# A change to a kernel

A Trainium2 kernel in Tile for eight cores. Each change is traced through the code before it is run; then its result is given, and at the end why.

## The inputs

From the reference program:

~~~python
kernel_name = 'mk_recurrent_d1_jaxref_r8_fd75f4'
~~~

The reference program's inputs, by name, type and shape, before any split over the cores:

~~~text
L0_attn_hidden: bfloat16 [2, 1024, 128]
L0_attn_norm1_w: bfloat16 [128]
L0_attn_norm2_w: bfloat16 [128]
L0_attn_g_wq: bfloat16 [128, 128]
L0_attn_g_kv_down: bfloat16 [128, 32]
L0_attn_g_k_up: bfloat16 [32, 32]
L0_attn_g_v_up: bfloat16 [32, 32]
L0_attn_g_wo: bfloat16 [128, 128]
L0_attn_l_wq: bfloat16 [128, 128]
L0_attn_l_wk: bfloat16 [128, 32]
L0_attn_l_wv: bfloat16 [128, 32]
L0_attn_l_wo: bfloat16 [128, 128]
L0_ffn_router_weight: bfloat16 [8, 128]
L0_ffn_router_bias: bfloat16 [8]
L0_ffn_gate_up_proj: bfloat16 [8, 512, 128]
L0_ffn_gate_up_proj_bias: bfloat16 [8, 512]
L0_ffn_down_proj: bfloat16 [8, 128, 256]
L0_ffn_down_proj_bias: bfloat16 [8, 128]
~~~

## The kernel

This version passes the check below.

~~~python
import numpy as np
import ml_dtypes
import concourse.bass as bass
from concourse import mybir
F32 = mybir.dt.float32
I32 = mybir.dt.int32
BF = mybir.dt.bfloat16
AF = mybir.ActivationFunctionType
ALU = mybir.AluOpType
AX = mybir.AxisListType
CORES = ("core_a", "core_b", "hbm")
G4 = ("core_b", "hbm")
GROUPS = [list(range(8))]
def input_shard_spec():
    return {
        "L0_attn_hidden": ("core_a", None, None),
        "L0_attn_g_wq": (None, G4),
        "L0_attn_g_k_up": (None, G4),
        "L0_attn_g_v_up": (None, G4),
        "L0_ffn_gate_up_proj": (CORES, None, None),
        "L0_ffn_gate_up_proj_bias": (CORES, None),
        "L0_ffn_down_proj": (CORES, None, None),
    }
def _rope_table(pos, base):
    inv = 1.0 / base ** (np.arange(0, 8, 2, dtype=np.float32) / np.float32(8))
    ang = pos[:, None].astype(np.float32) * inv[None, :].astype(np.float32)
    c, s = np.cos(ang), np.sin(ang)
    C = np.repeat(c, 2, axis=1)
    S = np.stack([-s, s], axis=-1).reshape(len(pos), 8)
    return np.stack([C, S], axis=1).astype(np.float32)
def _tables():
    g = _rope_table(np.arange(1024), 1000000.0).reshape(8, 128, 2, 8).transpose(1, 0, 2, 3)
    l = _rope_table(np.arange(288), 10000.0).reshape(3, 96, 2, 8).transpose(1, 0, 2, 3)
    cons = np.zeros((128, 176), np.float32)
    cons[:, :128] = g.reshape(128, 128)
    cons[:96, 128:] = l.reshape(96, 48)
    per = np.zeros((8, 128, 336), ml_dtypes.bfloat16)
    flags = np.zeros((8, 128, 8), np.float32)
    for c in range(8):
        b, j = divmod(c, 4)
        flags[c, :, 4 * b:4 * b + 4] = 1.0
        for kt, (q0, w) in enumerate(QW):
            kk = 96 * kt + np.arange(96)[:, None]
            qq = q0 + np.arange(w)[None, :]
            d = qq - kk
            m = (d >= 0) & (d < 32)
            if j == 0:
                m &= kk >= 32
            per[c, :96, QOFF[kt]:QOFF[kt] + w] = m
    per[:, :, 320:336] = flags.view(ml_dtypes.bfloat16)
    return cons, per
QW = ((32, 96), (96, 128), (192, 96))
QOFF = (0, 96, 224)
SCALE = float(1 / np.sqrt(8))
PMAX = float(7.0 * (1.0 + np.tanh(0.851 * 7.0)))
LATE = 5
BOUND_G = 16.0
BOUND_L = 16.0
def kernel(tc, ins, outs):
    nc = tc.nc
    cons_np, per_np = _tables()
    dr = dict(cons=nc.inline_tensor(cons_np, name="ropec"), per=nc.inline_tensor(per_np, name="percore"))
    with tc.sbuf_pool(name="sb", bufs=1) as sb, tc.sbuf_pool(name="wk", bufs=2) as wk, \
            tc.psum_pool(name="ps", bufs=1) as ps:
        aw = sb.tile([128, 8, 768], BF, name="aw")
        got = sb.tile([32, 8, 288], BF, name="got")
        ao = sb.tile([128, 8, 256], BF, name="ao")
        with tc.manual_schedule():
            with tc.collective(replica_groups=GROUPS, shared_outs=[aw[:], got[:], ao[0:64], ao[64:128]], sems=4) as cc:
                _body(tc, nc, ins, outs[0], dr, sb, wk, ps, cc, aw, got, ao)
def _body(tc, nc, ins, out, dr, sb, wk, ps, cc, aw, got, ao):
    V, A, T, P = nc.vector, nc.scalar, nc.tensor, nc.gpsimd
    x = ins["L0_attn_hidden"][0]
    r_w, r_a, *r_o = cc.sems
    def S_(dt=F32, n=1024):
        return ps.tile([128, n], dt, name="s", tag="s", bufs=2)
    def F_(dt=F32, n=512):
        return ps.tile([128, n], dt, name="f", tag="f", bufs=3)
    def tl(shape, dt, name):
        return sb.tile(shape, dt, name=name)
    def fill(eng, ap, val):
        two = np.array([val, val], ml_dtypes.bfloat16).view(np.float32)[0]
        eng.memset(ap.bitcast(F32), float(two))
    xa = tl([128, 8, 128], BF, "xa")
    xr = x.rearrange("(t p) d -> p t d", p=128)
    n1 = tl([128, 1], BF, "n1")
    wg = tl([128, 64], BF, "wg")
    kvu = tl([32, 16], BF, "kvu")
    cons = tl([128, 176], F32, "cons")
    nc.sync.dma_start(out=xa[:, 0:4], in_=xr[:, 0:4])
    nc.scalar.dma_start(out=n1[:], in_=ins["L0_attn_norm1_w"][:].unsqueeze(1))
    nc.sync.dma_start(out=wg[:, 32:64], in_=ins["L0_attn_g_kv_down"][:, :])
    nc.scalar.dma_start(out=wg[:, 0:32], in_=ins["L0_attn_g_wq"][:, :])
    nc.sync.dma_start(out=kvu[:, 0:8], in_=ins["L0_attn_g_k_up"][:, :])
    nc.scalar.dma_start(out=kvu[:, 8:16], in_=ins["L0_attn_g_v_up"][:, :])
    nc.sync.dma_start(out=xa[:, 4:8], in_=xr[:, 4:8])
    nc.sync.dma_start(out=cons[:], in_=dr["cons"][:, :])
    tabg = cons[:, 0:128].rearrange("p (t c d) -> p t c d", t=8, c=2)
    tabl = cons[0:96, 128:176].rearrange("p (t c d) -> p t c d", t=3, c=2)
    we = tl([128, 4, 128], BF, "we")
    wd = tl([128, 256], BF, "wd")
    gub = tl([128, 4], BF, "gub")
    nc.sync.dma_start(out=we[:], in_=ins["L0_ffn_gate_up_proj"][0].rearrange("(c p) d -> p c d", p=128))
    nc.sync.dma_start(out=gub[:], in_=ins["L0_ffn_gate_up_proj_bias"][0].rearrange("(c p) -> p c", p=128))
    nc.sync.dma_start(out=wd[:], in_=ins["L0_ffn_down_proj"][0])
    pid = nc.sync.partition_id()
    j = pid % 4
    xf = tl([128, 2, 128], BF, "xf")
    nc.sync.dma_start(out=xf[:], in_=x[bass.ds(j * 256, 256), :].rearrange("(p t) d -> p t d", t=2))
    xh = tl([32, 128], BF, "xh")
    nc.sync.dma_start(out=xh[:], in_=x[bass.ds((j * 256 + 992) % 1024, 32), :])
    rw = tl([8, 128], BF, "rw")
    nc.sync.dma_start(out=rw[:], in_=ins["L0_ffn_router_weight"][:, :])
    rb = tl([1, 8], BF, "rb")
    nc.sync.dma_start(out=rb[:], in_=ins["L0_ffn_router_bias"][:].unsqueeze(0))
    db = tl([8, 128], BF, "db")
    nc.sync.dma_start(out=db[:], in_=ins["L0_ffn_down_proj_bias"][:, :])
    per = tl([128, 336], BF, "per")
    nc.sync.dma_start(out=per[:], in_=dr["per"][bass.ds(pid, 1)].rearrange("o p f -> p (o f)"))
    flg = per[0:32, 320:336].bitcast(F32)
    wo4 = tl([32, 4, 128], BF, "wo4")
    nc.sync.dma_start(out=wo4[:], in_=ins["L0_attn_g_wo"].rearrange("(g p) d -> p g d", p=32))
    n2 = tl([128, 1], BF, "n2")
    nc.sync.dma_start(out=n2[:], in_=ins["L0_attn_norm2_w"][:].unsqueeze(1))
    wl = tl([128, 192], BF, "wl")
    nc.sync.dma_start(out=wl[:, 0:128], in_=ins["L0_attn_l_wq"][:, :])
    nc.sync.dma_start(out=wl[:, 128:160], in_=ins["L0_attn_l_wk"][:, :])
    nc.sync.dma_start(out=wl[:, 160:192], in_=ins["L0_attn_l_wv"][:, :])
    wo2 = tl([128, 128], BF, "wo2")
    nc.sync.dma_start(out=wo2[:], in_=ins["L0_attn_l_wo"][:, :])
    onec = tl([128, 1], BF, "onec")
    V.memset(onec[:], 1.0)
    scr = tl([128, 2], F32, "scr")
    A.activation(scr[:, 0:1], onec[:], AF.Sqrt)
    wm = tl([128, 512], BF, "wm")
    fill(V, wm[:], 0.0)
    eye = tl([128, 128], BF, "eye")
    fill(P, eye[:], 0.0)
    P.affine_select(out=eye[:], in_=eye[:], compare_op=ALU.not_equal, fill=1.0, base=0,
                    pattern=[[-1, 128]], channel_multiplier=1)
    cen = tl([128, 128], BF, "cen")
    V.tensor_scalar(cen[:], eye[:], -1.0 / 128, None, op0=ALU.add)
    zq = tl([128, 8, 4, 32], BF, "zq")
    zk = tl([128, 8, 4, 32], BF, "zk")
    va = tl([128, 8, 16], BF, "va")
    fill(V, zq[:].rearrange("p t h d -> p (t h d)"), 0.0)
    fill(V, zk[:].rearrange("p t h d -> p (t h d)"), 0.0)
    fill(P, va[:].rearrange("p t d -> p (t d)"), 1.0)
    cm = tl([128, 128], BF, "cm")
    fill(P, cm[:], 0.0)
    P.affine_select(out=cm[:], in_=cm[:], compare_op=ALU.is_ge, fill=-30000.0, base=0,
                    pattern=[[1, 128]], channel_multiplier=-1)
    kz = tl([128, 4, 1024], BF, "kz")
    eyef = tl([128, 128], F32, "eyef")
    P.tensor_copy(eyef[:], eye[:])
    one = tl([1, 128], BF, "one")
    P.memset(one[:], 1.0)
    mine = tl([32, 8, 288], BF, "mine")
    P.memset(mine[:, :, 0:32], 0.0)
    w2 = tl([128, 352], BF, "w2")
    n2f = tl([128, 1], F32, "n2f")
    wo8 = tl([32, 8, 128], BF, "wo8")
    zl = tl([96, 3, 4, 4, 32], BF, "zl")
    zlk = tl([96, 3, 4, 32], BF, "zlk")
    vl = tl([96, 3, 4, 160], BF, "vl")
    ol = tl([96, 160], BF, "ol")
    vl40 = vl[:].rearrange("p t g (i s) -> p t g i s", s=40)
    ol40 = ol[:].rearrange("p (i s) -> p i s", s=40)
    fill(P, zl[:].rearrange("p t i g d -> p (t i g d)"), 0.0)
    fill(P, zlk[:].rearrange("p t g d -> p (t g d)"), 0.0)
    fill(P, ol[:], 0.0)
    P.memset(ol40[:, :, 0:8], 1.0)
    fill(P, vl[:].rearrange("p t g c -> p (t g c)"), 0.0)
    acc = ps.tile([128, 512], F32, name="acc")
    def warm(n, w=512):
        for _ in range(n):
            T.matmul(acc[:, 0:w], lhsT=wm[:, 0:128], rhs=wm[:, 0:w], start=True, stop=True)
    def newton(y, u, p, n):
        it = wk.tile([128, 64], I32, name="rs_i")[0:p, 0:n]
        t1 = wk.tile([128, 64], F32, name="rs_t")[0:p, 0:n]
        V.tensor_single_scalar(it, u.bitcast(I32), 1, op=ALU.arith_shift_right)
        yield
        V.tensor_scalar(it, it, -1.0, float(0x5F3759DF), op0=ALU.mult, op1=ALU.add)
        yield
        y0 = it.bitcast(F32)
        for k in range(2):
            V.tensor_tensor(t1, y0, y0, op=ALU.mult)
            yield
            V.scalar_tensor_tensor(t1, t1, -0.5, u, op0=ALU.mult, op1=ALU.mult)
            yield
            V.scalar_tensor_tensor(y, t1, 1.5, y0, op0=ALU.add, op1=ALU.mult)
            yield
            y0 = y
    warm(4)
    mn = tl([128, 128], BF, "mn")
    V.tensor_scalar(mn[:], cen[:], n1[:], None, op0=ALU.mult)
    pw = F_()
    T.matmul(pw[0:32, 64:192], lhsT=wg[:, 32:64], rhs=mn[:], start=True, stop=True)
    T.matmul(pw[:, 0:32], lhsT=mn[:], rhs=wg[:, 0:32], start=True, stop=True)
    kdT = tl([32, 128], BF, "kdT")
    A.copy(kdT[:], pw[0:32, 64:192])
    w1 = tl([128, 88], BF, "w1")
    xT = tl([128, 1024], BF, "xT")
    qT = tl([128, 1024], BF, "qT")
    kT = tl([128, 1024], BF, "kT")
    st = tl([128, 11, 6], F32, "st")
    mv = tl([128, 11, 2], F32, "mv")
    uu = tl([128, 8, 6], F32, "uu")
    t5 = tl([128, 8], F32, "t5")
    rr = tl([128, 8, 6], F32, "rr")
    uo = tl([128, 3], F32, "uo")
    ro = tl([128, 3], F32, "ro")
    nm = tl([128, 3], F32, "nm")
    P.memset(uo[:], 1.0)
    sq = tl([128, 8, 40], F32, "sq")
    ra = tl([128, 8, 40], F32, "ra")
    rb_ = tl([128, 8, 40], F32, "rb_")
    ms = tl([128, 8, 5], F32, "ms")
    H = (slice(0, 4), slice(4, 8))
    qk4 = lambda ap: ap.rearrange("p t (h d) -> p t h d", d=8)
    tb = lambda hf, c: tabg[:, H[hf], c].unsqueeze(2).to_broadcast([128, 4, 5, 8])
    def xt_front(hf):
        p = F_(BF, 1024)
        for t in range(4):
            T.transpose(p[:, t * 128:(t + 1) * 128], xa[:, 4 * hf + t], eye[:])
        return p
    def stats(hf):
        for t in range(4 * hf, 4 * hf + 4):
            V.bn_stats(st[:, t], xa[:, t])
        for t in range(4 * hf, 4 * hf + 4):
            V.bn_aggr(mv[:, t], st[:, t])
    ppv = [S_()[:, 0:512].rearrange("p (t c) -> p t c", t=4) for _ in range(2)]
    def proj(hf):
        for t in range(4):
            T.matmul(ppv[hf][:, t, 0:88], lhsT=xT[:, (4 * hf + t) * 128:(4 * hf + t + 1) * 128], rhs=w1[:],
                     start=True, stop=True)
        A.activation(sq[:, H[hf]], ppv[hf][:, :, 0:40], AF.Square)
    p0 = xt_front(0)
    A.copy(xT[:, 0:512], p0[:, 0:512])
    stats(0)
    T.matmul(pw[:, 32:48], lhsT=kdT[:], rhs=kvu[:], start=True, stop=True)
    sw_in = pw[:, 0:40].rearrange("p (c two) -> p c two", two=2)
    sw_out = w1[:, 40:80].rearrange("p (c two) -> p c two", two=2)
    V.tensor_copy(sw_out[:, :, 0], sw_in[:, :, 1])
    V.tensor_copy(sw_out[:, :, 1], sw_in[:, :, 0])
    V.tensor_copy(w1[:, 0:40], pw[:, 0:40])
    V.tensor_copy(w1[:, 80:88], pw[:, 40:48])
    proj(0)
    p1 = xt_front(1)
    A.copy(xT[:, 512:1024], p1[:, 0:512])
    stats(1)
    proj(1)
    wc = tl([128, 4, 128], BF, "wc")
    P.tensor_tensor(wc[:], we[:], we[:, :, 0:1].to_broadcast([128, 4, 128]), op=ALU.subtract)
    P.tensor_copy(wc[:, 0:2, 0:1], gub[:, 0:2].unsqueeze(2))
    P.tensor_scalar(wc[:, 2:4, 0:1], gub[:, 2:4].unsqueeze(2), 1.0, None, op0=ALU.add)
    fill(P, kz[:].rearrange("p h n -> p (h n)"), 0.0)
    mw = tl([128, 768], BF, "mw")
    pe = F_(BF, 1024)
    for c in range(2):
        T.transpose(pe[:, 512 + c * 128:512 + (c + 1) * 128], wd[:, c * 128:(c + 1) * 128], eye[:])
    for c in range(4):
        T.transpose(pe[:, c * 128:(c + 1) * 128], wc[:, c], eye[:])
    V.tensor_reduce(ms[:, H[0]], qk4(sq[:, H[0]]), axis=AX.X, op=ALU.add)
    V.tensor_tensor(qk4(ra[:, H[0]]), qk4(ppv[0][:, :, 0:40]), tb(0, 0), op=ALU.mult)
    V.tensor_scalar(uu[:, :, 5], mv[:, 0:8, 1], 1.0 + 1e-6, 1e-11, op0=ALU.mult, op1=ALU.add)
    V.tensor_reduce(ms[:, H[1]], qk4(sq[:, H[1]]), axis=AX.X, op=ALU.add)
    V.tensor_scalar(t5[:], uu[:, :, 5], 1e-6, None, op0=ALU.mult)
    V.tensor_tensor(qk4(rb_[:, H[0]]), qk4(ppv[0][:, :, 40:80]), tb(0, 1), op=ALU.mult)
    V.scalar_tensor_tensor(uu[:, :, 0:5], ms[:], 0.125, t5[:].unsqueeze(2).to_broadcast([128, 8, 5]),
                           op0=ALU.mult, op1=ALU.add)
    P.tensor_tensor(ra[:, H[0]], ra[:, H[0]], rb_[:, H[0]], op=ALU.add)
    A.activation(rr[:], uu[:], AF.Sqrt)
    A.activation(scr[:, 1:2], onec[:], AF.Exp)
    A.copy(mw[:], pe[:, 0:768])
    inc_w = cc.remote_dma_broadcast_einops(aw[:], mw[:], remote_sem=r_w, repeat="R p f -> S p R f")
    V.tensor_tensor(qk4(ra[:, H[1]]), qk4(ppv[1][:, :, 0:40]), tb(1, 0), op=ALU.mult)
    rf = rr[:].rearrange("p t c -> p (t c)")
    V.reciprocal(rf, rf)
    okg = tl([128, 8, 5], F32, "okg")
    okb = tl([128, 40], BF, "okb")
    flagi = tl([1, 2], I32, "flagi")
    P.tensor_tensor(okg[:], rr[:, :, 0:5], rr[:, :, 0:5], op=ALU.mult)
    P.tensor_tensor(okg[:], okg[:], ms[:], op=ALU.mult)
    def norm_k(hf):
        V.tensor_tensor(zk[:, H[hf], :, 0:8], ra[:, H[hf], 32:40].unsqueeze(2).to_broadcast([128, 4, 4, 8]),
                        rr[:, H[hf], 4:5].unsqueeze(3).to_broadcast([128, 4, 4, 8]), op=ALU.mult)
    def norm_q(hf, eng=V):
        eng.tensor_tensor(zq[:, H[hf], :, 0:8], qk4(ra[:, H[hf]])[:, :, 0:4],
                          rr[:, H[hf], 0:4].unsqueeze(3).to_broadcast([128, 4, 4, 8]), op=ALU.mult)
    def norm_v(hf):
        V.tensor_tensor(va[:, H[hf], 0:8], ppv[hf][:, :, 80:88],
                        rr[:, H[hf], 5:6].to_broadcast([128, 4, 8]), op=ALU.mult)
    def turn(hf, z):
        pk = F_(BF, 1024)
        for t in range(4):
            T.transpose(pk[:, t * 128:(t + 1) * 128], z[:, 4 * hf + t].rearrange("p h d -> p (h d)"), eye[:])
        return pk
    norm_k(0)
    pk = turn(0, zk)
    norm_q(0)
    pq = turn(0, zq)
    A.copy(kT[:, 0:512], pk[:, 0:512])
    norm_v(0)
    for t in range(2):
        V.bn_stats(st[:, 8 + t], xf[:, t])
    V.bn_stats(st[0:32, 10], xh[:])
    V.tensor_copy(qT[:, 0:512], pq[:, 0:512])
    V.tensor_tensor(qk4(rb_[:, H[1]]), qk4(ppv[1][:, :, 40:80]), tb(1, 1), op=ALU.mult)
    norm_v(1)
    V.tensor_tensor(ra[:, H[1]], ra[:, H[1]], rb_[:, H[1]], op=ALU.add)
    norm_k(1)
    norm_q(1)
    xn = tl([128, 3, 128], F32, "xn")
    for t in range(2):
        V.bn_aggr(mv[:, 8 + t], st[:, 8 + t])
    V.bn_aggr(mv[0:32, 10], st[0:32, 10])
    V.tensor_scalar(uo[:, 0:2], mv[:, 8:10, 1], 1e-5, None, op0=ALU.add)
    V.tensor_scalar(uo[0:32, 2:3], mv[0:32, 10:11, 1], 1e-5, None, op0=ALU.add)
    for _ in newton(ro[:], uo[:], 128, 3):
        pass
    for t in range(2):
        V.tensor_scalar(xn[:, t], xf[:, t], mv[:, 8 + t, 0:1], ro[:, t:t + 1],
                        op0=ALU.subtract, op1=ALU.mult)
    V.tensor_scalar(xn[0:32, 2], xh[:], mv[0:32, 10, 0:1], ro[0:32, 2:3], op0=ALU.subtract, op1=ALU.mult)
    def prep1():
        pk, pq = turn(1, zk), turn(1, zq)
        yield
        V.tensor_copy(kT[:, 512:1024], pk[:, 0:512])
        V.tensor_copy(qT[:, 512:1024], pq[:, 0:512])
        for h in range(4):
            nc.sync.dma_start(out=kz[32 * h:32 * h + 32, h], in_=kT[32 * h:32 * h + 32, :])
        yield
    xnT = tl([128, 288], BF, "xnT")
    xnF = tl([128, 256], BF, "xnF")
    xnTf = tl([128, 288], F32, "xnTf")
    rwT = tl([128, 8], F32, "rwT")
    top = tl([128, 2, 8], F32, "top")
    cw = tl([128, 2, 8], F32, "cw")
    ew = tl([128, 2, 8], F32, "ew")
    nmx = tl([128, 2], F32, "nmx")
    ssum = tl([128, 2], F32, "ssum")
    cwh = tl([128, 2, 8], F32, "cwh")
    cwb = tl([128, 2, 8], BF, "cwb")
    cT = tl([8, 256], BF, "cT")
    y = tl([128, 2, 128], F32, "y")
    hT = tl([128, 8, 2, 256], BF, "hT")
    gg = tl([128, 2, 128], F32, "gg")
    def own():
        prw = F_(BF, 1024)
        T.transpose(prw[:, 0:8], rw[:], eye[0:8, 0:8])
        pxn = F_()
        T.transpose(pxn[:, 0:32], xn[0:32, 2], eyef[0:32, 0:32])
        for t in range(2):
            T.transpose(pxn[:, 32 + t * 128:160 + t * 128], xn[:, t], eyef[:])
        yield
        V.tensor_copy(rwT[:], prw[:, 0:8])
        V.tensor_copy(xnTf[:], pxn[:, 0:288])
        V.tensor_copy(xnF[:], xnTf[:, 32:288])
        P.memset(xnF[0:1, :], 1.0)
        P.tensor_copy(xnT[:, 0:32], xnTf[:, 0:32])
        P.tensor_copy(xnT[:, 32:288].rearrange("d (p t) -> d t p", t=2),
                      xnTf[:, 32:288].rearrange("d (t p) -> d t p", t=2))
        yield
        plg = F_()
        for t in range(2):
            T.matmul(plg[:, t * 8:t * 8 + 8], lhsT=xnTf[:, 32 + t * 128:160 + t * 128], rhs=rwT[:],
                     start=True, stop=False)
            T.matmul(plg[:, t * 8:t * 8 + 8], lhsT=one[0:1, :], rhs=rb[:], start=False, stop=True)
        for t in range(2):
            V.max(top[:, t], plg[:, t * 8:t * 8 + 8])
        V.tensor_single_scalar(okb[:], okg[:].rearrange("p t c -> p (t c)"), BOUND_G, op=ALU.is_le)
        P.tensor_scalar(nmx[:], top[:, :, 0], -1.0, None, op0=ALU.mult)
        yield
        for t in range(2):
            A.activation(ew[:, t], plg[:, t * 8:t * 8 + 8], AF.Exp, bias=nmx[:, t:t + 1])
        yield
        for t in range(2):
            V.scalar_tensor_tensor(cw[:, t], plg[:, t * 8:t * 8 + 8], top[:, t, 3:4], ew[:, t],
                                   op0=ALU.is_ge, op1=ALU.mult)
        V.tensor_reduce(ssum[:], cw[:], axis=AX.X, op=ALU.add)
        V.reciprocal(ssum[:], ssum[:])
        V.tensor_tensor(cwb[:], cw[:], ssum[:].unsqueeze(2).to_broadcast([128, 2, 8]), op=ALU.mult)
        V.tensor_scalar(ssum[:], ssum[:], 0.5, None, op0=ALU.mult)
        V.tensor_tensor(cwh[:], cw[:], ssum[:].unsqueeze(2).to_broadcast([128, 2, 8]), op=ALU.mult)
        yield
        pct = F_(BF, 1024)
        for t in range(2):
            T.transpose(pct[0:8, t * 128:(t + 1) * 128], cwb[:, t], eye[:])
        V.tensor_copy(cT[:], pct[0:8, 0:256])
        yield
        py = F_()
        for t in range(2):
            T.matmul(py[:, t * 128:(t + 1) * 128], lhsT=cT[:, t * 128:(t + 1) * 128], rhs=db[:],
                     start=True, stop=True)
        V.tensor_copy(y[:], py[:, 0:256].rearrange("p (t d) -> p t d", t=2))
        yield
    def ffn():
        cc.wait_inc(r_w, inc_w, acquire=[aw[:]])
        pg, pu, po, th, uc, wide = {}, {}, {}, {}, {}, {}
        def st_a(e, dst, o):
            if e < LATE or e == 7:
                dst[e] = F_()
            else:
                if o == 256:
                    wide[e] = S_()
                dst[e] = wide[e][:, 2 * o:2 * o + 512]
            for c in range(2):
                T.matmul(dst[e][:, c * 256:(c + 1) * 256], lhsT=aw[:, e, o + c * 128:o + (c + 1) * 128],
                         rhs=xnF[:], start=True, stop=True)
        def st_b(e):
            th[e] = wk.tile([128, 512], BF, name="th")
            A.activation(th[e][:], pg[e][:], AF.Tanh, scale=0.851)
            uc[e] = wk.tile([128, 512], BF, name="uc")
            if e < LATE:
                V.tensor_scalar(uc[e][:], pu[e][:], 8.0, -6.0, op0=ALU.min, op1=ALU.max)
            else:
                A.copy(uc[e][:], pu[e][:])
                V.tensor_scalar(uc[e][:], uc[e][:], 8.0, -6.0, op0=ALU.min, op1=ALU.max)
        def st_c1(e):
            g = wk.tile([128, 512], BF, name="gm")
            V.scalar_tensor_tensor(g[:], th[e][:], 1.0, pg[e][:], op0=ALU.add, op1=ALU.mult)
            V.tensor_scalar(g[:], g[:], PMAX, None, op0=ALU.min)
            return g
        def st_c2(e, g):
            (P if e < LATE else V).tensor_tensor(hT[:, e].rearrange("p c n -> p (c n)"), g[:], uc[e][:], op=ALU.mult)
        def st_c(e):
            st_c2(e, st_c1(e))
        def st_d(e):
            po[e] = F_()
            for t in range(2):
                for c in range(2):
                    T.matmul(po[e][:, t * 128:(t + 1) * 128], lhsT=hT[:, e, c, t * 128:(t + 1) * 128],
                             rhs=aw[:, e, 512 + c * 128:512 + (c + 1) * 128], start=(c == 0), stop=(c == 1))
        def st_e(e):
            if e < LATE - 2:
                for t in range(2):
                    V.scalar_tensor_tensor(y[:, t], po[e][:, t * 128:(t + 1) * 128], cwh[:, t, e:e + 1], y[:, t],
                                           op0=ALU.mult, op1=ALU.add)
                return
            yt = wk.tile([128, 2, 128], F32, name="yt")
            for t in range(2):
                A.activation(yt[:, t], po[e][:, t * 128:(t + 1) * 128], AF.Copy, scale=cwh[:, t, e:e + 1])
            P.tensor_tensor(y[:], y[:], yt[:], op=ALU.add)
        for e in range(LATE):
            st_a(e, pu, 256)
            if e > 1:
                st_e(e - 2)
            yield
            st_a(e, pg, 0)
            yield
            st_b(e)
            if e > 0:
                st_d(e - 1)
            yield
            if e == LATE - 1:
                g = st_c1(e)
            else:
                st_c(e)
                yield
        for e in (LATE, LATE + 1):
            st_a(e, pu, 256)
            st_a(e, pg, 0)
        yield "gate"
        st_c2(LATE - 1, g)
        for k in range(LATE, 10):
            if k < 8:
                st_b(k)
            st_e(k - 2)
            if k < 8:
                st_c(k)
            if k == LATE + 1:
                st_a(7, pu, 256)
                st_a(7, pg, 0)
            if k < 9:
                st_d(k - 1)
            yield
        thy = tl([128, 2, 128], F32, "thy")
        A.activation(thy[:], y[:], AF.Tanh, scale=0.5)
        V.scalar_tensor_tensor(gg[:], thy[:], 1.0, y[:], op0=ALU.add, op1=ALU.mult)
    def local_weights():
        P.tensor_copy(n2f[:], n2[:])
        P.tensor_scalar(w2[:, 0:160], wl[:, 0:160], n2f[:], None, op0=ALU.mult)
        P.tensor_scalar(w2[:, 320:352], wl[:, 160:192], n2f[:], None, op0=ALU.mult)
        w2i = w2[:, 0:160].rearrange("p (c two) -> p c two", two=2)
        w2s = w2[:, 160:320].rearrange("p (c two) -> p c two", two=2)
        yield
        P.tensor_copy(w2s[:, :, 0], w2i[:, :, 1])
        P.tensor_copy(w2s[:, :, 1], w2i[:, :, 0])
        yield
        for b in range(2):
            P.tensor_tensor(wo8[:, 4 * b:4 * b + 4], wo4[:],
                            flg[:, 4 * b:4 * b + 4].unsqueeze(2).to_broadcast([32, 4, 128]), op=ALU.mult)
            yield
    accv = acc[:, 0:288].rearrange("p (q h c) -> p q h c", q=8, h=4)
    att = tl([128, 8, 4, 8], BF, "att")
    rden = tl([128, 8, 4], F32, "rden")
    def score(qc, kb, hp):
        off = max(0, kb * 128 - qc * 512)
        w = 512 - off
        qs = qc * 512 + off
        sc = S_()
        scv = sc[:].rearrange("p (h c) -> p h c", h=2)
        diag = kb >= 4 * qc
        for i in range(2):
            h = 2 * hp + i
            rows = slice(32 * h, 32 * h + 32) if qc == 0 else slice(0, 128)
            kk = kT if qc == 0 else kz[:, h]
            T.matmul(scv[:, i, 0:w], lhsT=kk[rows, kb * 128:(kb + 1) * 128], rhs=qT[rows, qs:qs + w],
                     start=True, stop=not diag)
        if diag:
            for i in range(2):
                T.matmul(scv[:, i, 0:128], lhsT=eye[:], rhs=cm[:], start=False, stop=True)
        pt = wk.tile([128, 2, 512], BF, name="pt", bufs=5)
        A.activation(pt[:, :, 0:w], scv[:, :, 0:w], AF.Exp, scale=SCALE)
        return off, w, pt
    def close(jj):
        qs = slice(2 * jj, 2 * jj + 2)
        V.reciprocal(rden[:, qs], accv[:, qs, :, 8])
        V.tensor_tensor(att[:, qs], accv[:, qs, :, 0:8], rden[:, qs].unsqueeze(3).to_broadcast([128, 2, 4, 8]),
                        op=ALU.mult)
        yield
        pt = F_(BF, 1024)
        for t in range(2):
            T.transpose(pt[0:32, t * 128:(t + 1) * 128], att[:, 2 * jj + t].rearrange("p h d -> p (h d)"), eye[:])
        yield
        V.tensor_copy(mine[:, jj, 32:288], pt[0:32, 0:256])
        if jj < 3:
            V.tensor_copy(mine[:, jj + 1, 0:32], pt[0:32, 224:256])
        P.tensor_copy(mine[:, 4 + jj, 32:288], mine[:, jj, 32:288])
        if jj < 3:
            P.tensor_copy(mine[:, jj + 5, 0:32], mine[:, jj + 1, 0:32])
        yield
    g_p1, g_own, g_ffn, g_lw = prep1(), own(), ffn(), local_weights()
    steps = [(qc, kb, hp) for qc in range(2) for kb in range(4 * qc + 4) for hp in range(2)]
    plan = {0: [g_p1], 1: [g_p1], 2: [], 3: [g_own], 4: [g_own], 5: [g_own, g_lw]}
    for si in range(6, 24):
        plan[si] = [g_own, g_ffn, g_lw] if si < 10 else [g_own, g_ffn]
    done = {}
    nxt = 0
    gate = False
    for si, (qc, kb, hp) in enumerate(steps):
        while nxt < len(steps) and nxt <= si + 2:
            done[nxt] = score(*steps[nxt])
            nxt += 1
        off, w, pt = done.pop(si)
        for i in range(2):
            h = 2 * hp + i
            for q in reversed(range(off // 128, 4)):
                qt = 4 * qc + q
                T.matmul(accv[:, qt, h], lhsT=pt[:, i, q * 128 - off:(q + 1) * 128 - off], rhs=va[:, kb, 0:9],
                         start=(si == 0 and i == 0 and q == 3), stop=(kb == qt), skip_group_check=True)
        if si == 9:
            T.matmul(acc[0:1, 288:328], lhsT=onec[:], rhs=okb[:], start=False, stop=True, skip_group_check=True)
        if si == 12:
            with nc.allow_low_precision(reason="whole numbers up to 5120"):
                V.tensor_reduce(flagi[:, 0:1], acc[0:1, 288:328], axis=AX.X, op=ALU.add)
        for g in plan[si]:
            if g is g_ffn:
                if not gate:
                    gate = next(g) == "gate"
            else:
                next(g, None)
        if hp == 1 and kb >= 4 * qc and kb % 2 == 1:
            g = close(kb // 2)
            for d in range(1, 4):
                plan.setdefault(si + d, []).insert(0, g)
    for si in range(24, 27):
        for g in plan.get(si, []):
            next(g, None)
    while not gate:
        gate = next(g_ffn) == "gate"
    fg = nc.values_load(flagi[0:1, 0:1], min_val=0, max_val=128 * 40)
    with tc.If(fg < 128 * 40):
        _safe_global(tc, V, A, T, P, tl, wk, acc, att, rden, mine, qT, kz, va, eye)
    inc_a = cc.remote_dma_broadcast_einops(got[:], mine[:], remote_sem=r_a, rearrange="R p S f -> S p R f")
    for _ in g_lw:
        pass
    next(g_ffn)
    px = F_()
    T.matmul(px[:, 0:288], lhsT=eye[:], rhs=xnT[:], start=True, stop=False)
    cc.wait_inc(r_a, inc_a, acquire=[got[:]])
    for r in range(8):
        T.matmul(px[:, 0:288], lhsT=wo8[:, r], rhs=got[:, r], start=False, stop=(r == 7))
    x1T = tl([128, 288], BF, "x1T")
    V.tensor_copy(x1T[:], px[:, 0:288])
    x1q = tl([128, 288], BF, "x1q")
    V.tensor_tensor(x1q[:], x1T[:], x1T[:], op=ALU.mult)
    next(g_ffn)
    pa, pb = S_(), S_()
    pl = [pa[0:96, 0:512], pa[0:96, 512:1024], pb[0:96, 0:512]]
    for t in range(3):
        T.matmul(pl[t][:, 0:352], lhsT=x1T[:, t * 96:(t + 1) * 96], rhs=w2[:], start=True, stop=True)
    for t in range(3):
        T.matmul(pl[t][:, 352:353], lhsT=x1q[:, t * 96:(t + 1) * 96], rhs=onec[:], start=True, stop=True)
    sql = tl([96, 3, 160], F32, "sql")
    rl = tl([96, 3, 160], F32, "rl")
    rl2 = tl([96, 3, 160], F32, "rl2")
    ul = tl([96, 3, 21], F32, "ul")
    rrl = tl([96, 3, 21], F32, "rrl")
    msl = tl([96, 3, 20], F32, "msl")
    tl1 = tl([96, 3, 1], F32, "tl1")
    pv2 = pa[0:96].rearrange("p (t c) -> p t c", t=2)
    parts = ((slice(0, 2), pv2), (slice(2, 3), pb[0:96, 0:512].unsqueeze(1)))
    h8 = lambda ap: ap.rearrange("p t (h d) -> p t h d", d=8)
    for ts, pv in parts:
        A.activation(sql[:, ts], pv[:, :, 0:160], AF.Square)
    rope = []
    for ts, pv in parts:
        nt = ts.stop - ts.start
        tb = lambda c, ts=ts, nt=nt: tabl[:, ts, c].unsqueeze(2).to_broadcast([96, nt, 20, 8])
        rope.append(lambda ts=ts, pv=pv, tb=tb: V.tensor_tensor(h8(rl[:, ts]), h8(pv[:, :, 0:160]), tb(0), op=ALU.mult))
        rope.append(lambda ts=ts, pv=pv, tb=tb: V.tensor_tensor(h8(rl2[:, ts]), h8(pv[:, :, 160:320]), tb(1), op=ALU.mult))
    rope.append(lambda: V.tensor_tensor(rl[:], rl[:], rl2[:], op=ALU.add))
    for ts, pv in parts:
        V.tensor_scalar(ul[:, ts, 20:21], pv[:, :, 352:353], 1.0 / 128, 1e-6, op0=ALU.mult, op1=ALU.add)
    rope[0]()
    V.tensor_scalar(tl1[:], ul[:, :, 20:21], 1e-6, None, op0=ALU.mult)
    V.tensor_reduce(msl[:], h8(sql[:]), axis=AX.X, op=ALU.add)
    next(g_ffn)
    V.scalar_tensor_tensor(ul[:, :, 0:20], msl[:], 0.125, tl1[:].to_broadcast([96, 3, 20]),
                           op0=ALU.mult, op1=ALU.add)
    fill_in = rope[1:]
    for _ in newton(rrl[:].rearrange("p t c -> p (t c)"), ul[:].rearrange("p t c -> p (t c)"), 96, 63):
        if fill_in:
            fill_in.pop(0)()
    next(g_ffn)
    V.tensor_tensor(zlk[:, :, :, 0:8], rl[:, :, 128:160].rearrange("p t (g d) -> p t g d", g=4),
                    rrl[:, :, 16:20].unsqueeze(3).to_broadcast([96, 3, 4, 8]), op=ALU.mult)
    pk = F_(BF, 1024)
    for t in range(3):
        T.transpose(pk[:, t * 96:(t + 1) * 96], zlk[:, t].rearrange("p g d -> p (g d)"), eye[0:96, 0:96])
    okl = tl([96, 3, 20], F32, "okl")
    okm = tl([96, 60], BF, "okm")
    P.tensor_tensor(okl[:], rrl[:, :, 0:20], rrl[:, :, 0:20], op=ALU.mult)
    P.tensor_tensor(okl[:], okl[:], msl[:], op=ALU.mult)
    klT = tl([128, 288], BF, "klT")
    A.copy(klT[:], pk[:, 0:288])
    for t in range(3):
        V.tensor_tensor(zl[:, t, :, :, 0:8].rearrange("p i g d -> p g i d"),
                        rl[:, t, 0:128].rearrange("p (g i d) -> p g i d", g=4, i=4),
                        rrl[:, t, 0:16].rearrange("p (g i) -> p g i", g=4).unsqueeze(3)
                        .to_broadcast([96, 4, 4, 8]), op=ALU.mult)
    pq = [F_(BF, 1024), F_(BF, 1024)]
    qlT = tl([128, 4, 288], BF, "qlT")
    for t in range(3):
        for i in range(4):
            o = (i % 2) * 288 + t * 96
            T.transpose(pq[i // 2][:, o:o + 96], zl[:, t, i].rearrange("p g d -> p (g d)"), eye[0:96, 0:96])
    vln = tl([96, 3, 32], BF, "vln")
    A.copy(qlT[:, 2:4].rearrange("p i n -> p (i n)"), pq[1][:, 0:576])
    V.tensor_copy(qlT[:, 0:2].rearrange("p i n -> p (i n)"), pq[0][:, 0:576])
    for t in range(3):
        V.tensor_scalar(vln[:, t], pl[t][:, 320:352], rrl[:, t, 20:21], None, op0=ALU.mult)
    P.tensor_copy(vl40[:, :, :, :, 0:8],
                  vln[:].rearrange("p t (g d) -> p t g d", g=4).unsqueeze(3).to_broadcast([96, 3, 4, 4, 8]))
    V.tensor_single_scalar(okm[:], okl[:].rearrange("p t c -> p (t c)"), BOUND_L, op=ALU.is_le)
    nd = [acc, F_()]
    lsteps = [(kt, gh) for kt in range(3) for gh in range(2)]
    def lscore(kt, gh):
        q0, w = QW[kt]
        sc = S_()
        scv = sc[0:96].rearrange("p (g i c) -> p g i c", g=2, i=4)
        for i in range(4):
            for g2 in range(2):
                g = gh * 2 + g2
                T.matmul(scv[:, g2, i, 0:w], lhsT=klT[32 * g:32 * g + 32, kt * 96:(kt + 1) * 96],
                         rhs=qlT[32 * g:32 * g + 32, i, q0:q0 + w], start=True, stop=True)
        pt = wk.tile([96, 2, 4, 128], BF, name="ptl", bufs=5)
        A.activation(pt[:, :, :, 0:w], scv[:, :, :, 0:w], AF.Exp, scale=SCALE)
        mb = per[0:96, QOFF[kt]:QOFF[kt] + w].unsqueeze(1).unsqueeze(1).to_broadcast([96, 2, 4, w])
        V.tensor_tensor(pt[:, :, :, 0:w], pt[:, :, :, 0:w], mb, op=ALU.mult)
        return pt
    rdl = tl([128, 256], F32, "rdl")
    o2 = tl([128, 256], BF, "o2")
    fin = tl([128, 2, 128], F32, "fin")
    mo = tl([128, 2, 128], BF, "mo")
    def pv(kt, both):
        q0, w = QW[kt]
        for t in range(2):
            lo, hi = max(q0 - 32, 128 * t), min(q0 - 32 + w, 128 * t + 128)
            if lo >= hi:
                continue
            for i in range(4):
                for c, wt in ((0, lambda g: vl[:, kt, g, 32 * i:32 * i + 32]), (128, lambda g: ol[:, 32 * i:32 * i + 32])):
                    o = c + lo - 128 * t
                    for g in range(4):
                        T.matmul(nd[t][32 * g:32 * g + 32, o:o + hi - lo], lhsT=wt(g),
                                 rhs=both[g // 2][:, g % 2, i, lo - q0 + 32:hi - q0 + 32],
                                 start=(kt == t and i == 0 and c == 0), stop=(kt == t + 1 and i == 3),
                                 skip_group_check=True)
    def divide(t):
        o = slice(128 * t, 128 * t + 128)
        V.reciprocal(rdl[:, o], nd[t][:, 128:256])
        V.tensor_tensor(o2[:, o], nd[t][:, 0:128], rdl[:, o], op=ALU.mult)
    a0, a1 = lscore(0, 0), lscore(0, 1)
    T.matmul(nd[1][0:1, 300:360], lhsT=onec[0:96], rhs=okm[:], start=True, stop=True, skip_group_check=True)
    with nc.allow_low_precision(reason="whole numbers up to 5760"):
        V.tensor_reduce(flagi[:, 1:2], nd[1][0:1, 300:360], axis=AX.X, op=ALU.add)
    b0, b1 = lscore(1, 0), lscore(1, 1)
    pv(0, (a0, a1))
    c0, c1 = lscore(2, 0), lscore(2, 1)
    fl = nc.values_load(flagi[0:1, 1:2], min_val=0, max_val=96 * 60)
    with tc.If(fl < 96 * 60):
        _safe_local(tc, V, A, T, P, S_, tl, wk, nd, qlT, klT, vl, ol, per, eye, wm, (b0, b1, c0, c1))
    pv(1, (b0, b1))
    divide(0)
    pf = [F_()]
    half = (slice(0, 64), slice(64, 128))
    fin2, mo2, xf2, gg2 = (a[:].rearrange("p t d -> p (t d)") for a in (fin, mo, xf, gg))
    def out_x(h):
        for t in range(2):
            T.matmul(pf[h][half[h], t * 128:t * 128 + 128], lhsT=x1T[:, 32 + 128 * h + t:160 + 128 * h:2], rhs=eye[:],
                     start=(t == 0), stop=False, skip_group_check=True)
    def out_o(h):
        for t in range(2):
            T.matmul(pf[h][half[h], t * 128:t * 128 + 128], lhsT=o2[:, 128 * h + t:128 * h + 128:2], rhs=wo2[:],
                     start=False, stop=True, skip_group_check=True)
    def send(h):
        return cc.remote_dma_broadcast_einops(ao[half[h]], mo2[half[h]], remote_sem=r_o[h], repeat="R p f -> S p R f")
    pv(2, (c0, c1))
    out_x(0)
    out_o(0)
    for _ in g_ffn:
        pass
    V.scalar_tensor_tensor(fin2[half[0]], pf[0][half[0], 0:256], 0.5, gg2[half[0]], op0=ALU.mult, op1=ALU.mult)
    P.tensor_tensor(mo2[half[0]], fin2[half[0]], xf2[half[0]], op=ALU.add)
    inc0 = send(0)
    pf.append(F_())
    out_x(1)
    divide(1)
    out_o(1)
    for t in range(2):
        c = slice(128 * t, 128 * t + 128)
        V.scalar_tensor_tensor(fin2[half[1], c], pf[1][half[1], c], 0.5, gg2[half[1], c], op0=ALU.mult, op1=ALU.mult)
    for t, eng in ((0, P), (1, V)):
        c = slice(128 * t, 128 * t + 128)
        eng.tensor_tensor(mo2[half[1], c], fin2[half[1], c], xf2[half[1], c], op=ALU.add)
    inc1 = send(1)
    for h, inc in ((0, inc0), (1, inc1)):
        cc.wait_inc(r_o[h], inc, acquire=[ao[half[h]]])
        (nc.sync if h == 0 else nc.scalar).dma_start(
            out=out[:, :, :].rearrange("b n d -> (b n) d").rearrange("(r p t) d -> p r (t d)", r=8, t=2)[half[h]], in_=ao[half[h]])
def _safe_global(tc, V, A, T, P, tl, wk, acc, att, rden, mine, qT, kz, va, eye):
    wide = tl([128, 2048], BF, "sg_w")
    P.memset(wide[:], 0.0)
    P.affine_select(out=wide[:], in_=wide[:], compare_op=ALU.is_ge, fill=-1e30, base=1024,
                    pattern=[[-1, 2048]], channel_multiplier=1)
    kzf = kz[:].rearrange("p h n -> p (h n)")
    sx = acc[:].bitcast(BF)
    so = tl([128, 288], F32, "sg_o")
    with tc.For_i(0, 8, 1) as t, tc.For_i(0, 4, 1) as h:
        sm = wk.tile([128, 1024], F32, name="sg_s", bufs=1)
        for c in range(2):
            T.matmul(acc[:], lhsT=qT[:, bass.ds(t * 128, 128)], rhs=kzf[:, bass.ds(h * 1024 + 512 * c, 512)],
                     start=True, stop=True)
            A.copy(sm[:, 512 * c:512 * c + 512], acc[:])
        V.tensor_tensor(sm[:], sm[:], wide[:, bass.ds(1024 - t * 128, 1024)], op=ALU.add)
        mx = wk.tile([128, 1], F32, name="sg_m", bufs=1)
        V.reduce_max(mx[:], sm[:], axis=AX.X)
        V.tensor_scalar(mx[:], mx[:], -SCALE, None, op0=ALU.mult)
        pr = wk.tile([128, 1024], BF, name="sg_p", bufs=1)
        A.activation(pr[:], sm[:], AF.Exp, bias=mx[:], scale=SCALE)
        for kb in range(8):
            T.transpose(sx[:, kb * 128:(kb + 1) * 128], pr[:, kb * 128:(kb + 1) * 128], eye[:])
        ps = wk.tile([128, 1024], BF, name="sg_t", bufs=1)
        A.copy(ps[:], sx)
        for kb in range(8):
            T.matmul(acc[:, 0:9], lhsT=ps[:, kb * 128:(kb + 1) * 128], rhs=va[:, kb, 0:9],
                     start=(kb == 0), stop=(kb == 7))
        A.copy(so[:, bass.ds(t * 36 + h * 9, 9)], acc[:, 0:9])
    sov = so[:].rearrange("p (q h c) -> p q h c", q=8, h=4)
    V.reciprocal(rden[:], sov[:, :, :, 8])
    V.tensor_tensor(att[:], sov[:, :, :, 0:8], rden[:].unsqueeze(3).to_broadcast([128, 8, 4, 8]), op=ALU.mult)
    for t in range(8):
        T.transpose(sx[0:32, t * 128:(t + 1) * 128], att[:, t].rearrange("p h d -> p (h d)"), eye[:])
    at = tl([32, 4, 256], BF, "sg_a")
    A.copy(at[:].rearrange("p j n -> p (j n)"), sx[0:32])
    P.tensor_copy(mine[:, 0:4, 32:288], at[:])
    P.tensor_copy(mine[:, 1:4, 0:32], at[:, 0:3, 224:256])
    P.tensor_copy(mine[:, 4:8], mine[:, 0:4])
def _safe_local(tc, V, A, T, P, S_, tl, wk, nd, qlT, klT, vl, ol, per, eye, wm, later):
    for pt in later:
        P.memset(pt[:], 0.0)
    klz = tl([128, 4, 288], BF, "sl_k")
    vz = tl([96, 3, 4, 4, 128], BF, "sl_v")
    oz = tl([96, 4, 4, 128], BF, "sl_o")
    mk = tl([96, 3, 288], BF, "sl_m")
    for z in (klz, vz, oz, mk):
        P.memset(z[:], 0.0)
    for g in range(4):
        rows = slice(32 * g, 32 * g + 32)
        P.tensor_copy(klz[rows, g], klT[rows])
        P.tensor_copy(oz[:, g, :, rows], ol[:, 0:128].rearrange("p (i c) -> p i c", c=32))
        P.tensor_copy(vz[:, :, g, :, rows], vl[:, :, g, 0:128].rearrange("p t (i c) -> p t i c", c=32))
    for kt in range(3):
        q0, w = QW[kt]
        P.tensor_copy(mk[:, kt, q0:q0 + w], per[0:96, QOFF[kt]:QOFF[kt] + w])
    wide = tl([128, 384], F32, "sl_w")
    tr = S_(BF, 2048)
    for t in range(2):
        for c in range(2):
            o = 192 * t + 96 * c
            T.transpose(tr[:, o:o + 96], mk[:, t + c, 32 + 128 * t:160 + 128 * t], eye[0:96, 0:96])
    V.tensor_scalar(wide[:], tr[:, 0:384], 1e30, -1e30, op0=ALU.mult, op1=ALU.add)
    for dst in nd:
        T.matmul(dst[:, 0:256], lhsT=wm[:, 0:128], rhs=wm[:, 0:256], start=True, stop=True, skip_group_check=True)
    qlf = qlT[:].rearrange("p i n -> p (i n)")
    klf = klz[:].rearrange("p g n -> p (g n)")
    vzf = [vz[:, kt].rearrange("p g i c -> p (g i c)") for kt in range(3)]
    ozf = oz[:].rearrange("p g i c -> p (g i c)")
    with tc.For_i(0, 4, 1) as g, tc.For_i(0, 4, 1) as i:
        sc = S_()
        for t in range(2):
            T.matmul(sc[:, 192 * t:192 * t + 192], lhsT=qlf[:, bass.ds(i * 288 + 32 + 128 * t, 128)],
                     rhs=klf[:, bass.ds(g * 288 + 96 * t, 192)], start=True, stop=True)
        sm = wk.tile([128, 2, 192], F32, name="sl_s", bufs=1)
        A.copy(sm[:].rearrange("p t k -> p (t k)"), sc[:, 0:384])
        V.tensor_tensor(sm[:], sm[:], wide[:].rearrange("p (t k) -> p t k", t=2), op=ALU.add)
        mx = wk.tile([128, 2], F32, name="sl_x", bufs=1)
        V.tensor_reduce(mx[:], sm[:], axis=AX.X, op=ALU.max)
        V.tensor_scalar(mx[:], mx[:], -SCALE, None, op0=ALU.mult)
        pr = wk.tile([128, 2, 192], BF, name="sl_p", bufs=1)
        for t in range(2):
            A.activation(pr[:, t], sm[:, t], AF.Exp, bias=mx[:, t:t + 1], scale=SCALE)
        pT = S_(BF, 2048)
        for t in range(2):
            for c in range(2):
                o = 256 * t + 128 * c
                T.transpose(pT[0:96, o:o + 128], pr[:, t, 96 * c:96 * c + 96], eye[:])
        ps = wk.tile([96, 512], BF, name="sl_t", bufs=1)
        A.copy(ps[:], pT[0:96, 0:512])
        for t in range(2):
            for c in range(2):
                o = 256 * t + 128 * c
                for d, wt in ((0, vzf[t + c]), (128, ozf)):
                    T.matmul(nd[t][:, d:d + 128], lhsT=wt[:, bass.ds(g * 512 + i * 128, 128)],
                             rhs=ps[:, o:o + 128], start=False, stop=True, skip_group_check=True)
~~~

## The check

Each version is built for the chip and then run in the instruction-level simulator with its race detector on. The run must end, and the outputs must be finite and agree with the reference within bounds. A version can fail by a data race, a semaphore race, a deadlock, NaN or inf, wrong values, a read of memory that it has not written, or a refusal by the build. The simulator fills memory that was never written with NaN and refuses most reads of bytes that still belong to an earlier tile. Tile gives a tile its slot at its first write; tiles of one tag take their slots in the order in which the code first writes them, while other ready work may be reordered; a deadlock over slots is found when the kernel is built. The race detector takes semaphore waits and drains, with what follows from them, as order. Queue order serves between TensorE's matmuls and transposes, except in the row-tile case below; on another engine it does not order a compute instruction's write after an earlier compute instruction's read, whatever the distance. It also counts as data races, when nothing orders them, two engines on one PSUM bank and 32-partition quadrant, reads included; two matmuls from different row tiles of one tiling mode into one bank and quadrant; and two Pool instructions in which different Q7 cores both read or both write the same 16 partitions, the cores being counted from each operand's start partition. A wait on an engine's compute instruction covers its earlier compute instructions. Most reads of SBUF or PSUM bytes last written under another tensor's name are refused, padding included.

## Change 1, to the kernel above

~~~diff
--- before.py
+++ after.py
@@ -54,8 +54,8 @@
 SCALE = float(1 / np.sqrt(8))
 PMAX = float(7.0 * (1.0 + np.tanh(0.851 * 7.0)))
 LATE = 5
-BOUND_G = 16.0
-BOUND_L = 16.0
+BOUND_G = 1.0
+BOUND_L = 1.0
 def kernel(tc, ins, outs):
     nc = tc.nc
     cons_np, per_np = _tables()
~~~

### Trace

1. There is one hunk. `BOUND_G` and `BOUND_L` go from 16.0 to 1.0. `BOUND_G` is used in `V.tensor_single_scalar(okb[:], ..., BOUND_G, op=ALU.is_le)`, and `BOUND_L` in the same form for `okm`. No shape, bank, semaphore, tag or index changes. What can change is which side of `tc.If(fg < 128 * 40)` and `tc.If(fl < 96 * 60)` runs.

2. Instruction stream. Both If bodies are traced in either version, so allocation and slot order are as before. Immediate 1.0 is as legal for VectorE as 16.0. No new build refusal arises.

3. Which side runs globally? `uu[:, :, 0:5] = ms * 0.125 + t5`, where `t5` is about 1e-6 times (var + tiny). `rr` is 1/sqrt of that, and `okg = rr*rr*ms`, so okg = ms/(0.125 ms + t5), just under 8 whenever ms is well above 1e-6 times the variance. Under 16 every entry gives 1 and the count is 5120. Under 1.0 ordinary entries give 0, so the count falls below 5120 and `_safe_global` runs.

4. Does `_safe_global` compute the same result? At t=0, `wide[:, 1024:2048]` keeps column k where p - k >= 0. At t=3 the slice starts at 640 and keeps p + 384 - k >= 0. At t=7 it starts at 128 and keeps p + 896 - k >= 0. The mask is causal. `kzf` at h*1024 holds only head h's rows, the other rows being zero from `fill(P, kz...)`.

5. PSUM in that loop: score matmuls start fresh, `A.copy` empties acc, transposes overwrite `sx`, and the `kb == 0` matmul starts the value group. `so` gets columns t*36 + h*9, from 0 through 279..287, all 288. Then `mine[:, 0:4, 32:288]`, the halos and the copy to 4:8 are rewritten; `mine[:, 0, 0:32]` stays zero from its memset. This closes as a sound replacement.

6. Which side runs locally? `okl = rrl*rrl*msl`, again near 8, so is_le 1.0 gives 0 and the count is below 5760. `_safe_local` runs, after `pv(0, ...)` and before `pv(1, (b0, b1))`.

7. What does `_safe_local` leave? Pool zeroes `later`, which is b0, b1, c0, c1. Each `nd[t]` gets a zero matmul over 0:256 with start=True, then sixteen (g, i) trips add numerators at 0:128 and denominators at 128:256 with `start=False`. The intent is that later `pv` calls add zeros.

8. Pool copies `klz[rows, g]` start at partition 32g, after a 128-partition memset. Different Q7 cores then write the same partitions: for g=1, core 2 by the memset and core 0 by the copy. This is an overlapping write to one tile, which Tile tracks as WAW, the automatic ordering covering it. A small doubt stays on whether a wait is emitted.

9. Do later `pv` calls only add? The flag is `start=(kt == t and i == 0 and c == 0)`.
 - `pv(0)`, q0=32, w=96: t=0 covers 0..96; t=1 has lo=128, hi=96 and is skipped.
 - `pv(1)`, q0=96, w=128: t=0 covers 64..128 with start false. t=1 covers 128..192, and at i=0, c=0 start is True for g = 0..3, writing `nd[1][32g:32g+32, 0:64]`.
 - `pv(2)`, q0=192, w=96: only t=1, 160..256, start false.

 So the start of bank `nd[1]` falls after the If.

10. Effect of that start. The Trainium skill's PSUM page states that a first matmul clears the written-bits over the whole 2 KiB bank in each quadrant it writes and overwrites its output, while later matmuls overwrite where the bit is clear. With b0 and b1 zero, columns 0:64 become 0. The c=128 matmul finds clear bits at 128:192 and overwrites with 0; i = 1..3 add 0. `pv(2)` with c0, c1 zero adds 0 at 32:64 and 160:192, and overwrites 64:128 and 192:256 with 0. All of `nd[1][:, 0:256]` is zero: fallback numerators and denominators are gone.

11. `nd[0]` escapes: its start came in `pv(0)`, before the If, so later calls add zeros and `divide(0)` is sound.

12. `divide(1)`: `V.reciprocal(rdl[:, o], nd[1][:, 128:256])` takes 1/0, giving inf, and `nd[1][:, 0:128] * rdl` is 0*inf, NaN. `o2[:, 128:256]` goes through `out_o(1)` into `mo2[64:128]` and the output. TensorE queue order fixes start after fallback, so no schedule avoids it.

13. Weighing: the global branch holds; the local branch meets a start that wipes `nd[1]`, certain once the branch runs. The Pool overlap of step 8 is only possible. The forecast is inf from the reciprocal, then NaN in the outputs.

Verdict before the run: it produces NaN or inf (chance of passing: 7 in 100).

### Result

The version produced NaN or inf.

~~~text
concourse.bass_interp.WorkerFailure: Worker process crashed during simulation: 1 (exit code 1), 2 (exit code 1), 3 (exit code 1), 4 (exit code 1), 5 (exit code 1), 6 (exit code 1), 7 (exit code 1), 8 (exit code 1)
Worker 1 raised bass_rust.NonfiniteError: rdl_1112 has 16384 nonfinite elements, 100%
(The other workers' errors are in this exception's `raised`, and on stderr.)
~~~

## Trying a fix

Steps 9 to 12 found this: `pv(1)` starts `nd[1]` after the fallback. The 16384 nonfinite elements of `rdl_1112` are 128 by 128, the zero denominators inverted by `divide(1)`. The bank's start must precede `tc.If(fl < 96 * 60)`, so that `pv` only adds afterwards.

~~~diff
--- before.py
+++ after.py
@@ -688,5 +688,5 @@
                         T.matmul(nd[t][32 * g:32 * g + 32, o:o + hi - lo], lhsT=wt(g),
                                  rhs=both[g // 2][:, g % 2, i, lo - q0 + 32:hi - q0 + 32],
-                                 start=(kt == t and i == 0 and c == 0), stop=(kt == t + 1 and i == 3),
+                                 start=(kt == 0 and i == 0 and c == 0), stop=(kt == t + 1 and i == 3),
                                  skip_group_check=True)
     def divide(t):
@@ -695,5 +695,6 @@
         V.tensor_tensor(o2[:, o], nd[t][:, 0:128], rdl[:, o], op=ALU.mult)
     a0, a1 = lscore(0, 0), lscore(0, 1)
-    T.matmul(nd[1][0:1, 300:360], lhsT=onec[0:96], rhs=okm[:], start=True, stop=True, skip_group_check=True)
+    T.matmul(nd[1][:, 0:256], lhsT=wm[:, 0:128], rhs=wm[:, 0:256], start=True, stop=True, skip_group_check=True)
+    T.matmul(nd[1][0:1, 300:360], lhsT=onec[0:96], rhs=okm[:], start=False, stop=True, skip_group_check=True)
     with nc.allow_low_precision(reason="whole numbers up to 5760"):
         V.tensor_reduce(flagi[:, 1:2], nd[1][0:1, 300:360], axis=AX.X, op=ALU.add)
~~~

The zero product starts all four quadrants of `nd[1]` before the If. The count finds clear bits at 300:360 and overwrites; later `pv` calls add to zero or to the fallback's sums. `nd[0]` keeps its start in `pv(0)`. The new matmul is the tile's first write, where the count was, so slot order stands. The Pool overlap on `klz` in step 8 could still surface as a race, and the fallback's values have yet to be compared. Chance of passing: 80 in 100.

The patched version passed the check.

The run confirms the repair: with `nd[1]` opened before `tc.If(fl < 96 * 60)`, the outputs agree with the reference in the simulator (the patched version was not run on a chip). It cures the fault and keeps both bounds at 1.0. It costs one more matmul. The count's change to `start=False` was not tested alone; it keeps the set bits of `nd[1]` in quadrant 0. The race on `klz` that was held possible did not appear.

## Why change 1 failed

The Trainium skill's PSUM page gives the rule: a first matmul clears the written-bits of its whole bank in the quadrants it writes, and a later write without that flag overwrites where the bit is clear. The zeroed `b0`, `b1`, `c0` and `c1` therefore leave the sums alone while no start comes in the same bank and quadrants between the fallback and the read of the sums.

With 16.0 the fallback was skipped, so the late start destroyed nothing there.

On a chip the same order on TensorE destroys the sums by the skill page's rule, and `nd[1][:, 0:128]` times inf gives NaN in the output: the code shows harm, not only the checker's objection (not run).

The trace in hindsight. Step 9 decided it, by finding that the start of bank `nd[1]` comes in `pv(1)`, after the If; step 10 worked out where that leaves the columns. The step 8 doubt, Pool copies at start 32g after a full memset, is settled for the simulator: the patched version keeps that code and passes, so no detector report stands there. The global replacement of steps 4 and 5 also stands unchanged in the patched version.

To carry over. When a change makes a dormant fallback run, check each matmul that comes before the sums are read, in the PSUM banks and quadrants the fallback filled, for a `start=True`. Such a start overwrites its own output, and a later matmul without the flag then overwrites the sums it writes over instead of adding, even when its operand is zero. A start after the last read of the sums, or in other quadrants, does them no harm.
